# Last-batch tail rescheduled: second LayerNorm of the first token chunk moved to the Scalar engine, per-chunk hidden-layer interleaving, and a reordered start-up on the Vector engine

A Trainium2 kernel in raw Bass, reviewed for correctness before it was run.

## The reference

~~~python
import numpy as np
import jax
import jax.numpy as jnp
def _softmax(x, axis=-1):
    return jax.nn.softmax(x, axis=axis)
def _gelu(x):
    return jax.nn.gelu(x, approximate=True)
def _silu(x):
    return jax.nn.silu(x)
def _sigmoid(x):
    return jax.nn.sigmoid(x)
def _layernorm(x, axis=-1, eps=1e-05):
    m = jnp.mean(x, axis=axis, keepdims=True)
    v = jnp.var(x, axis=axis, keepdims=True)
    return (x - m) / jnp.sqrt(v + eps)
def _scatter_add(tgt, idx, src, axis=0):
    return tgt.at[idx].add(src)
def _segment_sum(src, seg, n):
    return jax.ops.segment_sum(src, seg, n)
kernel_name = 'mk_sandwich_d1_jaxref_r4_552781'
def setup_inputs(seed: int=0):
    np.random.seed(seed)
    _w = jnp.asarray
    def _L0_attn_setup():
        import jax, jax.numpy as jnp
        import numpy as np
        B, S, D, M, TOPK = (4, 512, 256, 4, 2)
        def _linear_scan(x_scan, a):
            def combine(c1, c2):
                a1, x1 = c1
                a2, x2 = c2
                return (a1 * a2, a2 * x1 + x2)
            _, h = jax.lax.associative_scan(combine, (a, x_scan), axis=-2)
            return h
        key = jax.random.key(seed)
        ks = jax.random.split(key, 8)
        s = 1.0 / np.sqrt(D)
        return {'x': jax.random.normal(ks[0], (B, S, D), jnp.float32), 'Wg': jax.random.uniform(ks[1], (M, D, D), jnp.float32, -s, s), 'bg': jax.random.uniform(ks[2], (M, D), jnp.float32, -s, s), 'Wv': jax.random.uniform(ks[3], (M, D, D), jnp.float32, -s, s), 'bv': jax.random.uniform(ks[4], (M, D), jnp.float32, -s, s), 'Wd': jax.random.uniform(ks[5], (M, D, D), jnp.float32, -s, s), 'bd': jnp.ones((M, D), jnp.float32), 'gate_W': jax.random.uniform(ks[6], (D, M), jnp.float32, -s, s)}
    _L0_attn_in = _L0_attn_setup()
    def _L0_ffn_setup():
        import jax, jax.numpy as jnp
        import numpy as np
        B, S, D, H, E = (64, 256, 256, 64, 8)
        EPS = 1e-05
        key = jax.random.key(seed)
        ks = jax.random.split(key, 8)
        x = jax.random.normal(ks[0], (B, S, D), jnp.float32)
        return {'x': x, 'ln_g': jnp.ones((D,), jnp.float32), 'ln_b': jnp.zeros((D,), jnp.float32), 'bn_g': jnp.ones((D,), jnp.float32), 'bn_b': jnp.zeros((D,), jnp.float32), 'bn_mean': jax.random.normal(ks[1], (D,), jnp.float32) * 0.01, 'bn_var': jnp.ones((D,), jnp.float32), 'Wr': jax.random.normal(ks[2], (D, E), jnp.float32) * 0.02, 'br': jnp.zeros((E,), jnp.float32), 'W_down': jax.random.normal(ks[3], (E, D, H), jnp.float32) * 0.02, 'b_down': jnp.zeros((E, H), jnp.float32), 'W_up': jax.random.normal(ks[4], (E, H, D), jnp.float32) * 0.02, 'b_up': jnp.zeros((E, D), jnp.float32)}
    _L0_ffn_in = _L0_ffn_setup()
    _d = {'L0_attn_x': _L0_attn_in['x'], 'L0_attn_Wg': _L0_attn_in['Wg'], 'L0_attn_bg': _L0_attn_in['bg'], 'L0_attn_Wv': _L0_attn_in['Wv'], 'L0_attn_bv': _L0_attn_in['bv'], 'L0_attn_Wd': _L0_attn_in['Wd'], 'L0_attn_bd': _L0_attn_in['bd'], 'L0_attn_gate_W': _L0_attn_in['gate_W'], 'L0_ffn_ln_g': _L0_ffn_in['ln_g'], 'L0_ffn_ln_b': _L0_ffn_in['ln_b'], 'L0_ffn_bn_g': _L0_ffn_in['bn_g'], 'L0_ffn_bn_b': _L0_ffn_in['bn_b'], 'L0_ffn_bn_mean': _L0_ffn_in['bn_mean'], 'L0_ffn_bn_var': _L0_ffn_in['bn_var'], 'L0_ffn_Wr': _L0_ffn_in['Wr'], 'L0_ffn_br': _L0_ffn_in['br'], 'L0_ffn_W_down': _L0_ffn_in['W_down'], 'L0_ffn_b_down': _L0_ffn_in['b_down'], 'L0_ffn_W_up': _L0_ffn_in['W_up'], 'L0_ffn_b_up': _L0_ffn_in['b_up']}
    _x0 = _d['L0_attn_x']
    _d['L0_attn_x'] = jax.random.normal(jax.random.fold_in(jax.random.key(seed), 1), (8, 1024, 256), dtype=_x0.dtype)
    del _x0
    return _d
def reference(L0_attn_x, L0_attn_Wg, L0_attn_bg, L0_attn_Wv, L0_attn_bv, L0_attn_Wd, L0_attn_bd, L0_attn_gate_W, L0_ffn_ln_g, L0_ffn_ln_b, L0_ffn_bn_g, L0_ffn_bn_b, L0_ffn_bn_mean, L0_ffn_bn_var, L0_ffn_Wr, L0_ffn_br, L0_ffn_W_down, L0_ffn_b_down, L0_ffn_W_up, L0_ffn_b_up):
    def _L0_attn_ref(x, Wg, bg, Wv, bv, Wd, bd, gate_W):
        import jax, jax.numpy as jnp
        import numpy as np
        B, S, D, M, TOPK = (4, 512, 256, 4, 2)
        def _linear_scan(x_scan, a):
            def combine(c1, c2):
                a1, x1 = c1
                a2, x2 = c2
                return (a1 * a2, a2 * x1 + x2)
            _, h = jax.lax.associative_scan(combine, (a, x_scan), axis=-2)
            return h
        gate_logits = jnp.einsum('bsd,dm->bsm', x, gate_W)
        top_vals, top_idx = jax.lax.top_k(gate_logits, TOPK)
        weights = jax.nn.softmax(top_vals, axis=-1)
        g = jnp.einsum('bsd,mde->mbse', x, Wg) + bg[:, None, None, :]
        v = jnp.einsum('bsd,mde->mbse', x, Wv) + bv[:, None, None, :]
        d = jnp.einsum('bsd,mde->mbse', x, Wd) + bd[:, None, None, :]
        x_scan = jax.nn.sigmoid(g) * jnp.tanh(v)
        a = 0.001 + 0.998 * jax.nn.sigmoid(d)
        h = _linear_scan(x_scan, a)
        comb = jnp.sum(jax.nn.one_hot(top_idx, M, dtype=x.dtype) * weights[..., None], axis=-2)
        return jnp.einsum('bsm,mbsd->bsd', comb, h)
    def _L0_ffn_ref(x, ln_g, ln_b, bn_g, bn_b, bn_mean, bn_var, Wr, br, W_down, b_down, W_up, b_up):
        import jax, jax.numpy as jnp
        import numpy as np
        B, S, D, H, E = (64, 256, 256, 64, 8)
        EPS = 1e-05
        mu = jnp.mean(x, axis=-1, keepdims=True)
        var = jnp.var(x, axis=-1, keepdims=True)
        z = (x - mu) * jax.lax.rsqrt(var + EPS) * ln_g + ln_b
        z_sent = jnp.mean(z, axis=1)
        z_bn = (z_sent - bn_mean) * jax.lax.rsqrt(bn_var + EPS) * bn_g + bn_b
        probs = jax.nn.softmax(z_bn @ Wr + br, axis=-1)
        idx = jnp.argmax(probs, axis=-1)
        gate = jnp.take_along_axis(probs, idx[:, None], axis=1)[:, 0]
        h = jax.nn.relu(jnp.einsum('bsd,bdh->bsh', z, W_down[idx]) + b_down[idx][:, None, :])
        y = jnp.einsum('bsh,bhd->bsd', h, W_up[idx]) + b_up[idx][:, None, :]
        return y * gate[:, None, None]
    x = L0_attn_x
    x = x + _layernorm(_L0_attn_ref(_layernorm(x, axis=-1), L0_attn_Wg, L0_attn_bg, L0_attn_Wv, L0_attn_bv, L0_attn_Wd, L0_attn_bd, L0_attn_gate_W), axis=-1)
    x = x + _layernorm(_L0_ffn_ref(_layernorm(x, axis=-1), L0_ffn_ln_g, L0_ffn_ln_b, L0_ffn_bn_g, L0_ffn_bn_b, L0_ffn_bn_mean, L0_ffn_bn_var, L0_ffn_Wr, L0_ffn_br, L0_ffn_W_down, L0_ffn_b_down, L0_ffn_W_up, L0_ffn_b_up), axis=-1)
    return x
_drawn_inputs = setup_inputs
def setup_inputs(seed=0):
    import zlib
    import numpy as np
    out = dict(_drawn_inputs(seed))
    spreads = {'L0_attn_bd': (1.0, 0.2),
     'L0_ffn_ln_g': (1.0, 0.2),
     'L0_ffn_ln_b': (0.0, 0.532),
     'L0_ffn_bn_g': (1.0, 0.6),
     'L0_ffn_bn_b': (0.0, 2.0),
     'L0_ffn_bn_var': (1.0, 0.6),
     'L0_ffn_br': (0.0, 0.8),
     'L0_ffn_b_down': (0.0, 0.1),
     'L0_ffn_b_up': (0.0, 0.1)}
    factors = {'L0_attn_bg': 5.764, 'L0_ffn_bn_mean': 64.0, 'L0_ffn_Wr': 8.0}
    for name, (base, spread) in spreads.items():
        noise = np.random.default_rng([zlib.crc32(name.encode()), seed]).standard_normal(out[name].shape)
        drawn = base * np.exp(spread * noise) if base else spread * noise
        out[name] = jnp.asarray(drawn.astype(out[name].dtype))
    for name, factor in factors.items():
        out[name] = (out[name] * factor).astype(out[name].dtype)
    return out
~~~

## The kernel before

This version passed the check below.

Parts that the change does not touch are left out, as marked.

~~~python
from collections import namedtuple
from contextlib import ExitStack
import concourse.bass as bass
from concourse import mybir
ALU = mybir.AluOpType
ACT = mybir.ActivationFunctionType
AX = mybir.AxisListType
F32 = mybir.dt.float32
F16 = mybir.dt.float16
I32 = mybir.dt.int32
P = 128
EPS = 1e-5
X_SCALE = 2.0 ** 11
W_SCALE = 2.0 ** 8
H_SCALE = 2.0 ** 6
Q_W = 1 / (X_SCALE * W_SCALE)
GATE, DECAY, VALUE = range(3)
KINDS = (GATE, DECAY, VALUE)
BANKS = 3
CHUNK = 512
Batch = namedtuple("Batch", "n par cut")
Piece = namedtuple("Piece", "q plane c")
def mixer_kernel(nc, x, Wg, bg, Wv, bv, Wd, bd, gate_W, ln_g, ln_b, bn_g, bn_b, bn_mean, bn_var,
                 Wr, br, W_down, b_down, W_up, b_up, out):
    B, S, D = x.shape
    M = Wg.shape[0]
    E, _, H = W_down.shape
    KT = D // P
    T = S // P
    C = S // CHUNK
    PLANES = M * KT
    EVAC = PLANES * 3 * C
    ADDS = PLANES - KT
    assert KT == 2 and T == 8 and C == 2 and M == 4 and 2 * H == P and EVAC % BANKS == 0
    assert B % 2 == 0 and B >= 4
    BIAS = {GATE: 0, VALUE: PLANES, DECAY: 2 * PLANES}
    LN_G, LN_B, BN_G, BN_B, BN_MEAN, BN_VAR = (3 * PLANES + KT * j for j in range(6))
    B_DOWN = BN_VAR + KT
    VECS = B_DOWN + E
    UP1 = KT * 2 * H
    UP2 = UP1 + D
    HB = UP2 + D
    EXPERT = HB + 2
    x_t = x.rearrange("b (t p) d -> b p t d", p=P)
    out_t = out.rearrange("b (t p) d -> b p t d", p=P)
    comb_dram = nc.dram_tensor("comb_dram", [2, M * S], F32, kind="Internal").ap()
    with ExitStack() as ctx:
        def sb(name, shape, dt=F32):
            return ctx.enter_context(nc.sbuf_tensor(name, shape, dt))
        def sem(name):
            return ctx.enter_context(nc.semaphore(name))
# ... lines 52 to 82 left out
        comb_all = sb("comb_all", [P, M, S])
        carry = sb("carry", [P, PLANES])
        h32 = sb("h32", [P, S])
        up_in1 = sb("up_in1", [P, S], F16)
        up_in2 = sb("up_in2", [P, S], F16)
        down_stage = u_split[:].bitcast(F32).rearrange("p a k (e j) -> p (a k e) j", j=P).rearrange(
            "p (e k) j -> p e k j", k=KT)
        up_stage = resid[:]
        up_bias_stage = acc[:, 1].rearrange("p a (e j) -> p (a e) j", j=D)
        stats = {k: sb("stats_" + k, [P, T, 6]) for k in "xaty"}
        moments = {k: sb("moments_" + k, [P, 5, T]) for k in "xaty"}
        root_in = {k: sb("root_in_" + k, [P, T]) for k in "xaty"}
        root = {k: sb("root_" + k, [P, T]) for k in "xaty"}
        mul_by = {k: sb("mul_by_" + k, [P, T]) for k in "xty"}
        mean = {k: sb("mean_" + k, [P, T]) for k in "xt"}
        add_y = sb("add_y", [P, T])
        shift_a = sb("shift_a", [P, T])
        logit = sb("logit", [P, T, M])
        beats = sb("beats", [P, 6, T])
        rank = sb("rank", [P, T, M])
        chosen = sb("chosen", [P, T, M])
        chosen_logit = sb("chosen_logit", [P, T, M])
        pair_sum = sb("pair_sum", [P, T])
        margin = sb("margin", [P, T, M])
        share = sb("share", [P, T, M])
        comb = sb("comb", [P, M, T])
        comb_rows = sb("comb_rows", [M * T, P])
        u_sums = sb("u_sums", [P, KT, C])
        z_mean = sb("z_mean", [P, 3, KT])
        z_all = sb("z_all", [P, KT, P])
        r8 = sb("r8", [P, 8, E])
        r1 = sb("r1", [P, 8])
        index = sb("index", [P, 1], I32)
        ps_main = ctx.enter_context(nc.psum_tensor("ps_main", [P, BANKS, CHUNK], F32))
        ps_aux = ctx.enter_context(nc.psum_tensor("ps_aux", [P, 4, CHUNK], F32))
        ps_misc = ctx.enter_context(nc.psum_tensor("ps_misc", [P, CHUNK], F32))
# ... lines 119 to 140 left out
        weighed = sem("weighed")
        summed = sem("summed")
        x_loaded = [sem(f"x_loaded{c}") for c in range(C)]
        x_link = sem("x_link")
        x_root_in, x_root, x_scaled = sem("x_root_in"), sem("x_root"), sem("x_scaled")
        x_normed, x_turned = sem("x_normed"), sem("x_turned")
        xh_ready, xl_ready = sem("xh_ready"), sem("xl_ready")
        gates_done, mix_link, margin_ready = sem("gates_done"), sem("mix_link"), sem("margin_ready")
        share_ready, comb_ready, comb_turned = sem("share_ready"), sem("comb_ready"), sem("comb_turned")
        comb_copied, comb_saved = sem("comb_copied"), sem("comb_saved")
        comb_loaded = [sem(f"comb_loaded{m}") for m in range(M)]
        a_turned, a_link, a_root_in, a_root = sem("a_turned"), sem("a_link"), sem("a_root_in"), sem("a_root")
        t_free, t_ready, t_link = sem("t_free"), sem("t_ready"), sem("t_link")
        t_root_in, t_root, t_scaled, u_ready, u_turned = (
            sem("t_root_in"), sem("t_root"), sem("t_scaled"), sem("u_ready"), sem("u_turned"))
        uh_ready, ul_ready = sem("uh_ready"), sem("ul_ready")
        route_link, z_ready, route_done = sem("route_link"), sem("z_ready"), sem("route_done")
        delta_ready, sig_ready, index_ready = sem("delta_ready"), sem("sig_ready"), sem("index_ready")
        index_seen, expert_loaded = sem("index_seen"), sem("expert_loaded")
        down_done, hp_ready = sem("down_done"), sem("hp_ready")
        h_ready, hh_ready = sem("h_ready"), sem("hh_ready")
        up_in_ready, up_done = sem("up_in_ready"), sem("up_done")
        y_link, y_root_in, y_root, out_link = sem("y_link"), sem("y_root_in"), sem("y_root"), sem("out_link")
        y_scaled = sem("y_scaled")
        y_used, y_normed = sem("y_used"), sem("y_normed")
        out_ready, out_stored = sem("out_ready"), sem("out_stored")
        MIX_LINKS, ROUTE_LINKS, STAT_LINKS, OUT_LINKS = 12, 12, 4, 2
        def iterations(eng, run, last):
            def turn(j, r):
                return Batch(2 * j + r, r % 2, False)
            run(turn(0, 0), turn(0, 1), None)
# ... lines 172 to 181 left out
        def tokens(c):
            return slice(0, S) if c is None else chunk(c)
        def tiles(c):
            return range(T) if c is None else range(c * T // C, (c + 1) * T // C)
        def span(c):
            return slice(tiles(c)[0], tiles(c)[-1] + 1)
        def units(c):
            return C if c is None else 1
        def done(b, c=None):
            return C * b.n + (C if c is None else c + 1)
        def pieces(b):
# ... lines 193 to 204 left out
        def states(pc):
            return hid[:, pc.q % 4, tokens(None) if pc.c is None else chunk(pc.q // 4 % 2)]
        def t_rows(b):
            return x_in[:, b.par] if b.cut else resid
        block = ctx.enter_context(nc.Block())
        @block.sync
        def _(sp):
# ... lines 212 to 236 left out
            def store(pv):
                sp.wait_ge(out_ready, done(pv))
                sp.dma_start(out_t[bass.ds(pv.n, 1)].rearrange("a p t d -> p (a t) d"), resid[:]
                             ).then_inc(out_stored, 16)
# ... lines 241 to 277 left out
            def run(bt, nx, pv):
                if pv:
                    sp.wait_ge(t_ready, done(pv))
                load_x(nx)
                if pv:
# ... lines 283 to 294 left out
            def last(bt, pv):
# ... lines 296 to 298 left out
                for c in range(C):
                    sp.wait_ge(out_ready, done(bt, c))
                    sp.dma_start(out_t[bt.n, :, span(c)], t_rows(bt)[:, span(c)]).then_inc(out_stored, 16)
                sp.wait_ge(out_stored, 16 * (B + C - 1))
            iterations(sp, run, last)
        @block.gpsimd
        def _(pool):
# ... lines 306 to 313 left out
            for e in range(E):
                pool.memset(order8[:, e:e + 1], float(E - e)).then_inc(pool_consts, 1)
            def power(key, ready, rooted, b, c=None):
                pool.wait_ge(ready, done(b, c))
                pool.tensor_tensor(root[key][:, span(c)], root_in[key][:, span(c)], neg_half[:, span(c)],
                                   ALU.pow).then_inc(rooted, units(c))
            pool.wait_ge(pool_consts, 2 + M + E)
            for c in range(C):
# ... lines 322 to 335 left out
            def run(bt, nx, pv):
# ... lines 337 to 339 left out
                for p in range(PLANES):
                    if p == 1:
                        if pv:
                            power("a", a_root_in, a_root, pv)
                        else:
                            bn_power()
                    if p == 2 and pv:
                        power("t", t_root_in, t_root, pv)
                    if p == 3:
                        power("x", x_root_in, x_root, nx)
                    multiply(bt, pcs[p])
                    if p == 6 and pv:
                        power("y", y_root_in, y_root, pv)
                    if p >= 3:
                        add(bt, pcs[p - 1])
            def last(bt, pv):
                pcs = pieces(bt)
                add(pv, pieces(pv)[-1])
                for pc in pcs[:-1]:
                    if pc.q == 2:
                        power("a", a_root_in, a_root, pv)
                    multiply(bt, pc)
                    if pc.q == 3:
                        power("t", t_root_in, t_root, pv)
                    if pc.q == 14:
                        power("a", a_root_in, a_root, bt, 0)
                    if pc.q >= 2 and pcs[pc.q - 1].plane >= KT:
                        add(bt, pcs[pc.q - 1])
                    if pc.q == 11:
                        power("y", y_root_in, y_root, pv)
                add(bt, pcs[-2])
                power("t", t_root_in, t_root, bt, 0)
                power("a", a_root_in, a_root, bt, 1)
                power("t", t_root_in, t_root, bt, 1)
                for c in range(C):
                    power("y", y_root_in, y_root, bt, c)
            iterations(pool, run, last)
        @block.scalar
        def _(act):
            first = Batch(0, 0, False)
            def mixer_high(m):
                for kind in KINDS:
                    act.wait_ge(w_loaded[m][kind], 16)
                    act.activation(w_hi[:, 3 * m + kind], w_stage[:, m % 2, kind], ACT.Copy, scale=W_SCALE
                                   ).then_inc(w_hi_ready, 1)
            def high_x(nx, c=None):
                act.wait_ge(x_turned, done(nx, c if nx is first else None))
                for cc in chunks(c):
                    for k in range(KT):
                        act.activation(xh[:, nx.par, k, chunk(cc)], ps_aux[:, KT * cc + k], ACT.Copy
                                       ).then_inc(xh_ready, 1)
            def shares(nx):
                act.wait_ge(margin_ready, nx.n + 1)
                act.activation(share[:], margin[:], ACT.Sigmoid).then_inc(share_ready, 1)
            def evacuate(bt, i, bank, first):
                pc, c, kind = bank
                m, half = divmod(pc.plane, KT)
# ... lines 397 to 406 left out
                act.activation(staged(buf, pc, c), ps_main[:, i % BANKS],
                               ACT.Tanh if kind == VALUE else ACT.Sigmoid,
                               bias=vecs[:, col:col + 1], scale=Q_W).then_inc(main_read, 1)
                if kind == VALUE and c == chunks(pc.c)[-1]:
                    act.wait_ge(main_read, EVAC * bt.n + i)
                    d = staged(decay_s, pc, pc.c)
                    act.activation(d, d, ACT.Copy, bias=0.001, scale=0.998).then_inc(decay_ready, 1)
            def high_u(pv, c=None):
                act.wait_ge(u_turned, done(pv, c if pv.cut else None))
                for cc in chunks(c):
                    for k in range(KT):
                        act.activation(uh[:, k, chunk(cc)], ps_aux[:, KT * cc + k], ACT.Copy,
                                       accum_out=u_sums[:, k, cc:cc + 1]).then_inc(uh_ready, 1)
            def router_sigmoids(pv):
                act.wait_ge(delta_ready, pv.n + 1)
                act.activation(r8[:, 1], r8[:, 0], ACT.Sigmoid)
                act.activation(r8[:, 2], r8[:, 0], ACT.Sigmoid, scale=-1.0).then_inc(sig_ready, 1)
            def hidden_part(pv, c):
                act.wait_ge(down_done, done(pv, c))
                act.activation(h32[H:P, chunk(c)], ps_aux[H:P, 2 + c], ACT.Identity,
                               bias=expert[H:P, HB:HB + 2].bitcast(F32), scale=Q_W * H_SCALE).then_inc(hp_ready, 1)
            def high_h(pv, c):
                act.wait_ge(h_ready, done(pv, c))
                act.activation(up_in1[0:H, chunk(c)], h32[0:H, chunk(c)], ACT.Relu).then_inc(hh_ready, 1)
            act.wait_ge(pool_consts, 2 + M + E)
# ... lines 432 to 434 left out
            act.wait_ge(gw_loaded, 16)
            act.activation(gw[:, :, 0], gw_stage[:], ACT.Copy, scale=W_SCALE).then_inc(gw_hi_ready, 1)
            high_x(first, 1)
            act.wait_ge(vecs_ready, 1)
# ... lines 439 to 458 left out
            def scale_rows(ts):
                for t in ts:
                    act.activation(y_rows[:, t], ps_tok[:, t], ACT.Identity, bias=add_y[:, t:t + 1],
                                   scale=mul_by["y"][:, t:t + 1]).then_inc(y_normed, 1)
            def last(bt, pv):
                for i, bank in enumerate(banks(bt)):
                    if i in (43, 44, 45, 46):
                        act.wait_ge(y_scaled, pv.n + 1)
                        scale_rows((2 * (i - 43), 2 * (i - 43) + 1))
                    if i in (23, 24):
                        high_u(pv, i - 23)
                    if i == 27:
                        router_sigmoids(pv)
                    if i in (34, 35):
                        hidden_part(pv, i - 34)
                    if i in (36, 37):
                        high_h(pv, i - 36)
                    evacuate(bt, i, bank, False)
                for c in range(C):
                    high_u(bt, c)
                router_sigmoids(bt)
                for c in range(C):
                    hidden_part(bt, c)
                for c in range(C):
                    high_h(bt, c)
                for c in range(C):
                    act.wait_ge(y_scaled, B + c)
                    scale_rows(tiles(c))
            iterations(act, run, last)
        @block.vector
        def _(dve):
            def linker(sem_, base, unit=1):
                count = [0]
                def link(ins):
                    count[0] += unit
                    ins.then_inc(sem_, unit)
                    dve.wait_ge(sem_, base + count[0])
                return link
            def chunk_linker(sem_, links, b, c):
                return linker(sem_, C * links * b.n + links * (c or 0), units(c))
            def moments_of(key, rows, link, c=None):
                for t in tiles(c):
                    ins = dve.bn_stats(out=stats[key][:, t], in_=rows(t))
                link(ins)
                even, odd = stats[key][:, span(c), 0:3], stats[key][:, span(c), 3:6]
                mom = moments[key][:, :, span(c)]
                dve.tensor_tensor(mom[:, 0], even[:, :, 1], odd[:, :, 1], ALU.add)
                dve.tensor_tensor(mom[:, 1], even[:, :, 2], odd[:, :, 2], ALU.add)
# ... lines 507 to 513 left out
            def mixer_low(m):
                for kind in KINDS:
                    low_matrix(m, kind)
            def x_moments(nx, c=None):
                for cc in chunks(c):
                    dve.wait_ge(x_loaded[cc], 16 * nx.n + 16)
                moments_of("x", lambda t: x_in[:, nx.par, t], chunk_linker(x_link, STAT_LINKS, nx, c), c)
                dve.tensor_scalar(root_in["x"][:, span(c)], moments["x"][:, 4, span(c)], 1 / D, EPS,
                                  ALU.mult, ALU.add).then_inc(x_root_in, units(c))
            def normalise(key, rows, root_ready, scaled, ready, b, c=None):
                dve.wait_ge(root_ready, done(b, c))
                s = span(c)
                dve.tensor_scalar(mul_by[key][:, s], root[key][:, s], X_SCALE, None, ALU.mult)
                dve.tensor_scalar(mean[key][:, s], moments[key][:, 0, s], 0.5, None, ALU.mult
                                  ).then_inc(scaled, units(c))
                dve.wait_ge(scaled, done(b, c))
                for t in tiles(c):
                    ins = dve.tensor_scalar(normed[:, t], rows[:, t], mean[key][:, t:t + 1],
                                            mul_by[key][:, t:t + 1], ALU.subtract, ALU.mult)
                ins.then_inc(ready, units(c))
            def normalise_x(nx, c=None):
                normalise("x", x_in[:, nx.par], x_root, x_scaled, x_normed, nx, c)
            def normalise_t(pv, c=None):
                normalise("t", t_rows(pv), t_root, t_scaled, u_ready, pv, c)
            def low_x(nx, c=None):
                for cc in chunks(c):
                    for k in range(KT):
                        dve.wait_ge(xh_ready, KT * C * nx.n + KT * cc + k + 1)
                        dve.tensor_tensor(xl[:, nx.par, k, chunk(cc)], ps_aux[:, KT * cc + k],
                                          xh[:, nx.par, k, chunk(cc)], ALU.subtract).then_inc(xl_ready, 1)
            def rank_mixers(nx):
                link = linker(mix_link, MIX_LINKS * nx.n)
                dve.wait_ge(gates_done, nx.n + 1)
                link(dve.tensor_scalar(logit[:], ps_gates[:, :, 0], Q_W, None, ALU.mult))
                link(dve.scalar_tensor_tensor(logit[:], ps_gates[:, :, 1], Q_W, logit[:], ALU.mult, ALU.add))
                b = beats[:].rearrange("p c t -> p t c")
                pairs, at = [], 0
                for d in range(1, M):
                    n = M - d
                    ins = dve.tensor_tensor(b[:, :, at:at + n], logit[:, :, 0:n], logit[:, :, d:M], ALU.is_ge)
# ... lines 554 to 568 left out
            def weights_of(nx):
                dve.wait_ge(share_ready, nx.n + 1)
                dve.tensor_tensor(comb[:].rearrange("p m t -> p t m"), share[:], chosen[:], ALU.mult
                                  ).then_inc(comb_ready, 1)
            def copy_weights(nx, first):
                dve.wait_ge(comb_turned, nx.n + 1)
                if not first:
                    dve.wait_ge(comb_saved, 16 * nx.n)
                dve.tensor_copy(comb_rows[:], ps_comb).then_inc(comb_copied, 1)
            def scan(bt, pc, first):
                dve.wait_ge(decay_ready, PLANES * bt.n + pc.q + 1)
                dve.wait_ge(input_ready, PLANES * bt.n + pc.q + 1)
# ... lines 581 to 608 left out
            def add(bt, pc):
# ... lines 610 to 612 left out
                dve.tensor_tensor(a, a, states(pc), ALU.add).then_inc(summed, 1)
            def a_moments(pv, c=None):
                dve.wait_ge(a_turned, done(pv, c))
                moments_of("a", lambda t: ps_tok[:, t], chunk_linker(a_link, STAT_LINKS, pv, c), c)
                dve.tensor_scalar(root_in["a"][:, span(c)], moments["a"][:, 4, span(c)], 1 / D, EPS,
                                  ALU.mult, ALU.add).then_inc(a_root_in, units(c))
            def residual(pv, c=None):
                dve.wait_ge(a_root, done(pv, c))
                if not pv.cut:
                    dve.wait_ge(t_free, pv.n + 1)
# ... lines 623 to 625 left out
                for t in tiles(c):
                    ins = dve.scalar_tensor_tensor(t_rows(pv)[:, t], ps_tok[:, t], root["a"][:, t:t + 1],
                                                   x_in[:, pv.par, t], ALU.mult, ALU.add)
                ins.then_inc(t_ready, units(c))
            def t_moments(pv, c=None):
                dve.wait_ge(t_ready, done(pv, c))
                moments_of("t", lambda t: t_rows(pv)[:, t], chunk_linker(t_link, STAT_LINKS, pv, c), c)
                dve.tensor_scalar(root_in["t"][:, span(c)], moments["t"][:, 4, span(c)], (1.0 + EPS) / D, EPS * EPS,
                                  ALU.mult, ALU.add).then_inc(t_root_in, units(c))
            def low_u(pv, c=None):
                for cc in chunks(c):
# ... lines 637 to 669 left out
            def join_h(pv, c):
                dve.wait_ge(hp_ready, done(pv, c))
                dve.scalar_tensor_tensor(h32[0:H, chunk(c)], ps_aux[0:H, 2 + c], Q_W * H_SCALE, h32[H:P, chunk(c)],
                                         ALU.mult, ALU.add).then_inc(h_ready, 1)
            def low_h(pv, c=None):
                for cc in chunks(c):
                    dve.wait_ge(hh_ready, done(pv, cc))
                dve.tensor_copy(up_in2[0:H, tokens(c)], up_in1[0:H, tokens(c)])
                dve.scalar_tensor_tensor(up_in1[H:P, tokens(c)], h32[0:H, tokens(c)], 0.0, up_in1[0:H, tokens(c)],
                                         ALU.max, ALU.subtract).then_inc(up_in_ready, units(c))
            def y_moments(pv, c=None):
                dve.wait_ge(up_done, done(pv, c))
                if c != 1:
                    dve.scalar_tensor_tensor(r1[:, 6:7], r1[:, 5:6], 1 / D, r1[:, 5:6], ALU.mult, ALU.mult)
                moments_of("y", lambda t: ps_tok[:, t], chunk_linker(y_link, STAT_LINKS, pv, c), c)
                dve.tensor_scalar(root_in["y"][:, span(c)], moments["y"][:, 4, span(c)], r1[:, 6:7], EPS,
                                  ALU.mult, ALU.add).then_inc(y_root_in, units(c))
            def scale_y(pv, c=None):
                link = chunk_linker(out_link, OUT_LINKS, pv, c)
                s = span(c)
                dve.wait_ge(y_root, done(pv, c))
                link(dve.tensor_scalar(mul_by["y"][:, s], root["y"][:, s], r1[:, 5:6], None, ALU.mult))
                link(dve.scalar_tensor_tensor(add_y[:, s], moments["y"][:, 0, s], -0.5, mul_by["y"][:, s],
                                              ALU.mult, ALU.mult))
                dve.tensor_tensor(add_y[:, s], add_y[:, s], shift_a[:, s], ALU.subtract).then_inc(y_scaled, 1)
            def add_scaled(pv):
                for t in range(T):
                    ins = dve.scalar_tensor_tensor(resid[:, t], ps_tok[:, t], mul_by["y"][:, t:t + 1],
                                                   resid[:, t], ALU.mult, ALU.add)
                ins.then_inc(y_used, 1)
            def shift_out(pv):
                dve.wait_ge(y_used, pv.n + 1)
                dve.wait_ge(y_scaled, pv.n + 1)
                for t in range(T):
                    ins = dve.tensor_scalar(resid[:, t], resid[:, t], add_y[:, t:t + 1], None, ALU.add)
                ins.then_inc(out_ready, C)
            def finish_late(b, c):
                rows = t_rows(b)
                for t in tiles(c):
                    dve.wait_ge(y_normed, T * b.cut + t + 1)
                    ins = dve.tensor_tensor(rows[:, t], y_rows[:, t], rows[:, t], ALU.add)
                ins.then_inc(out_ready, units(c))
            first = Batch(0, 0, False)
            dve.memset(up_in2[H:P, :], 0.0)
            dve.memset(experts[H:P, :, UP2:HB], 0.0).then_inc(rows_zero, 1)
            for c in range(C):
                x_moments(first, c)
            normalise_x(first, 0)
            low_matrix(0, GATE)
            normalise_x(first, 1)
            low_x(first, 0)
            low_matrix(0, DECAY)
            dve.wait_ge(vecs_turned, 1)
            dve.tensor_copy(vecs[:], ps_vecs).then_inc(vecs_ready, 1)
            low_matrix(0, VALUE)
            low_x(first, 1)
            dve.wait_ge(rows_zero, 1)
            for row in (64, 96):
                dve.memset(up_in2[row:row + 1, :], H_SCALE).then_inc(consts, 1)
            dve.wait_ge(gw_hi_ready, 1)
            dve.scalar_tensor_tensor(gw[:, :, 1], gw_stage[:], W_SCALE, gw[:, :, 0], ALU.mult, ALU.subtract
                                     ).then_inc(gw_lo_ready, 1)
            dve.wait_ge(pool_consts, 2 + M + E)
            def prepare_router(link):
                dve.wait_ge(vecs_ready, 1)
                v = {k: vecs[:, c:c + KT] for k, c in (("g", LN_G), ("b", LN_B), ("bg", BN_G), ("bb", BN_B),
# ... lines 736 to 741 left out
                link(dve.tensor_tensor(route_add[:], small[:, 4], v["bb"], ALU.add))
                link(dve.scalar_tensor_tensor(route_mul[:], small[:, 2], 1 / (X_SCALE * S), v["g"], ALU.mult, ALU.mult))
            def prepare_down(link, k):
                dve.wait_ge(experts_loaded, 16 * 8)
# ... lines 746 to 759 left out
            def prepare_biases(link):
# ... lines 761 to 771 left out
                dve.tensor_scalar(experts[:, :, HB:HB + 2].bitcast(F32).rearrange("p e a -> p (e a)"), r8[:, 0],
                                  H_SCALE, None, ALU.mult).then_inc(experts_ready, 1)
            def piece(b, pc, first=False):
                scan(b, pc, first)
                weigh(b, pc)
            def run(bt, nx, pv):
# ... lines 778 to 800 left out
                if pv:
                    route_in(pv)
                    low_u(pv)
                    dve.wait_ge(u_turned, done(pv))
                else:
                    dve.wait_ge(x_turned, C)
# ... lines 807 to 838 left out
            def last(bt, pv):
                pcs = pieces(bt)
                a_moments(pv)
                piece(bt, pcs[0])
                residual(pv)
                piece(bt, pcs[1])
                t_moments(pv)
                piece(bt, pcs[2])
                normalise_t(pv)
                for q in (3, 4, 5):
                    piece(bt, pcs[q])
                route_in(pv)
                piece(bt, pcs[6])
                route_logits(pv)
                low_u(pv)
                piece(bt, pcs[7])
                route_pick(pv)
                for q in (8, 9):
                    piece(bt, pcs[q])
                for c in range(C):
                    join_h(pv, c)
                low_h(pv)
                piece(bt, pcs[10])
                y_moments(pv)
                piece(bt, pcs[11])
                scale_y(pv)
                for q in (12, 13):
                    piece(bt, pcs[q])
                a_moments(bt, 0)
                piece(bt, pcs[14])
                residual(bt, 0)
                multiply(bt, pcs[15])
                piece(bt, pcs[15])
                add(bt, pcs[15])
                t_moments(bt, 0)
                a_moments(bt, 1)
                normalise_t(bt, 0)
                residual(bt, 1)
                t_moments(bt, 1)
                low_u(bt, 0)
                normalise_t(bt, 1)
                route_in(bt)
                low_u(bt, 1)
                route_logits(bt)
                route_pick(bt)
                finish_late(pv, None)
                for c in range(C):
                    join_h(bt, c)
                for c in range(C):
                    low_h(bt, c)
                for c in range(C):
                    y_moments(bt, c)
                for c in range(C):
                    scale_y(bt, c)
                for c in range(C):
                    finish_late(bt, c)
            iterations(dve, run, last)
        @block.tensor
        def _(pe):
            def turn_rows(ready, c):
                for cc in chunks(c):
                    for k in range(KT):
                        for t in tiles(cc):
                            ins = pe.transpose(ps_aux[:, KT * cc + k, tile(t % (T // C))],
                                               normed[:, t, k * P:(k + 1) * P], ident[:])
                ins.then_inc(ready, units(c))
            def turn_x(nx, c=None):
                pe.wait_ge(x_normed, done(nx, c))
                turn_rows(x_turned, c)
            def gates(nx):
# ... lines 909 to 919 left out
            def turn_weights(nx):
                pe.wait_ge(comb_ready, nx.n + 1)
                pe.transpose(ps_comb, comb[:].rearrange("p m t -> p (m t)"), ident[:]).then_inc(comb_turned, 1)
            def product(bt, i, bank, first):
                pc, c, kind = bank
                m, half = divmod(pc.plane, KT)
                if pc.plane == 0 and kind == GATE:
                    pe.wait_ge(xh_ready, KT * C * bt.n + KT * (c + 1))
                    pe.wait_ge(xl_ready, KT * C * bt.n + KT * (c + 1))
                if first and half == 0 and c == 0:
                    pe.wait_ge(w_hi_ready, 3 * m + kind + 1)
                    pe.wait_ge(w_lo_ready, 3 * m + kind + 1)
                if not (first and i < BANKS):
                    pe.wait_ge(main_read, EVAC * bt.n + i - BANKS + 1)
                n = 0
                for k in range(KT):
                    for w, v in ((w_hi, xh), (w_lo, xh), (w_hi, xl)):
                        ins = pe.matmul(ps_main[:, i % BANKS], w[:, 3 * m + kind, k, half * P:(half + 1) * P],
                                        v[:, bt.par, k, chunk(c)], start=(n == 0), stop=(n == 3 * KT - 1))
                        n += 1
                ins.then_inc(main_filled, 1)
            def turn_a(pv, c=None):
                pe.wait_ge(summed, ADDS * pv.n + ADDS * (1 + (c or 0)))
                for t in tiles(c):
                    for k in range(KT):
                        ins = pe.transpose(ps_tok[:, t, k * P:(k + 1) * P], acc[:, pv.par, k, tile(t)], ident[:])
                ins.then_inc(a_turned, units(c))
            def turn_u(pv, c=None):
                pe.wait_ge(u_ready, done(pv, c))
                turn_rows(u_turned, c)
            def route(pv):
                pe.wait_ge(z_ready, pv.n + 1)
                for k in range(KT):
                    ins = pe.matmul(ps_route, z_all[:, k], wr[:, k], start=(k == 0), stop=(k == KT - 1))
                ins.then_inc(route_done, 1)
            def down(pv):
                pe.wait_ge(expert_loaded, 16 * pv.n + 16)
                pe.wait_ge(ul_ready, KT * C * (pv.n + 1))
                for c in range(C):
                    i = 0
                    for k in range(KT):
                        for v in (uh, ul):
                            ins = pe.matmul(ps_aux[:, 2 + c], expert[:, 2 * k * H:(2 * k + 2) * H],
                                            v[:, k, chunk(c)], start=(i == 0), stop=(i == 2 * KT - 1))
                            i += 1
                    ins.then_inc(down_done, 1)
            def up(pv, c=None):
                pe.wait_ge(up_in_ready, done(pv, c))
                for t in tiles(c):
                    pe.matmul(ps_tok[:, t], up_in1[:, tile(t)], expert[:, UP1:UP2], start=True, stop=False)
                    ins = pe.matmul(ps_tok[:, t], up_in2[:, tile(t)], expert[:, UP2:HB], start=False, stop=True)
                ins.then_inc(up_done, units(c))
            first = Batch(0, 0, False)
            pe.wait_ge(ident_ready, 1)
# ... lines 974 to 1017 left out
                    if i == 44:
                        turn_weights(nx)
                    product(bt, i, bank, pv is None)
            def last(bt, pv):
                for i, bank in enumerate(banks(bt)):
                    if i == 8:
                        turn_a(pv)
                    if i == 23:
                        turn_u(pv)
                    if i == 27:
                        route(pv)
                    if i == 35:
                        down(pv)
                    if i == 40:
                        up(pv)
                    if i == 46:
                        pe.wait_ge(y_normed, T // C)
                        turn_a(bt, 0)
                    product(bt, i, bank, False)
                pe.wait_ge(y_normed, T)
                turn_a(bt, 1)
                turn_u(bt, 0)
                turn_u(bt, 1)
                route(bt)
                down(bt)
                for c in range(C):
                    up(bt, c)
            iterations(pe, run, last)
_INS = ["L0_attn_x", "L0_attn_Wg", "L0_attn_bg", "L0_attn_Wv", "L0_attn_bv", "L0_attn_Wd", "L0_attn_bd",
        "L0_attn_gate_W", "L0_ffn_ln_g", "L0_ffn_ln_b", "L0_ffn_bn_g", "L0_ffn_bn_b", "L0_ffn_bn_mean",
        "L0_ffn_bn_var", "L0_ffn_Wr", "L0_ffn_br", "L0_ffn_W_down", "L0_ffn_b_down", "L0_ffn_W_up",
        "L0_ffn_b_up"]
def kernel(**inputs):
# ... lines 1051 to 1055 left out
    for name in _INS:
        a = np.ascontiguousarray(inputs[name])
        arrays[f"in_{name}"] = a
        args.append(nc.dram_tensor(f"in_{name}", a.shape, mybir.dt.from_np(a.dtype), kind="ExternalInput").ap())
    shape = inputs["L0_attn_x"].shape
    args.append(nc.dram_tensor("out", shape, F32, kind="ExternalOutput").ap())
# ... lines 1062 to 1065 left out
~~~

## The change

The change shortens the un-overlapped tail of the last batch and the start-up of the first. In the tail, the Vector engine computes only a factor and a shift for chunk 0 (`scale_t`), and the Scalar engine applies them as `scale * t + bias` while the Vector engine normalises chunk 1. The mixing statistics of both chunks now follow the last scan piece, and the hidden layer runs chunk by chunk so that the up projection of chunk 0 can start earlier. At start-up, chunk 0 of x is normalised and split before the Vector engine normalises chunk 1.

~~~diff
--- before.py
+++ after.py
@@ -94,8 +94,9 @@
         root_in = {k: sb("root_in_" + k, [P, T]) for k in "xaty"}
         root = {k: sb("root_" + k, [P, T]) for k in "xaty"}
         mul_by = {k: sb("mul_by_" + k, [P, T]) for k in "xty"}
         mean = {k: sb("mean_" + k, [P, T]) for k in "xt"}
+        shift_t = sb("shift_t", [P, T])
         add_y = sb("add_y", [P, T])
         shift_a = sb("shift_a", [P, T])
         logit = sb("logit", [P, T, M])
         beats = sb("beats", [P, 6, T])
@@ -152,8 +153,9 @@
         a_turned, a_link, a_root_in, a_root = sem("a_turned"), sem("a_link"), sem("a_root_in"), sem("a_root")
         t_free, t_ready, t_link = sem("t_free"), sem("t_ready"), sem("t_link")
         t_root_in, t_root, t_scaled, u_ready, u_turned = (
             sem("t_root_in"), sem("t_root"), sem("t_scaled"), sem("u_ready"), sem("u_turned"))
+        t_factor, u_first_ready = sem("t_factor"), sem("u_first_ready")
         uh_ready, ul_ready = sem("uh_ready"), sem("ul_ready")
         route_link, z_ready, route_done = sem("route_link"), sem("z_ready"), sem("route_done")
         delta_ready, sig_ready, index_ready = sem("delta_ready"), sem("sig_ready"), sem("index_ready")
         index_seen, expert_loaded = sem("index_seen"), sem("expert_loaded")
@@ -360,18 +362,17 @@
                         power("a", a_root_in, a_root, pv)
                     multiply(bt, pc)
                     if pc.q == 3:
                         power("t", t_root_in, t_root, pv)
-                    if pc.q == 14:
-                        power("a", a_root_in, a_root, bt, 0)
                     if pc.q >= 2 and pcs[pc.q - 1].plane >= KT:
                         add(bt, pcs[pc.q - 1])
                     if pc.q == 11:
                         power("y", y_root_in, y_root, pv)
                 add(bt, pcs[-2])
-                power("t", t_root_in, t_root, bt, 0)
-                power("a", a_root_in, a_root, bt, 1)
-                power("t", t_root_in, t_root, bt, 1)
+                for c in range(C):
+                    power("a", a_root_in, a_root, bt, c)
+                for c in range(C):
+                    power("t", t_root_in, t_root, bt, c)
                 for c in range(C):
                     power("y", y_root_in, y_root, bt, c)
             iterations(pool, run, last)
         @block.scalar
@@ -473,14 +474,18 @@
                         hidden_part(pv, i - 34)
                     if i in (36, 37):
                         high_h(pv, i - 36)
                     evacuate(bt, i, bank, False)
+                act.wait_ge(t_scaled, done(bt, 0))
+                for t in tiles(0):
+                    ins = act.activation(normed[:, t], t_rows(bt)[:, t], ACT.Identity, bias=shift_t[:, t:t + 1],
+                                         scale=mul_by["t"][:, t:t + 1])
+                ins.then_inc(u_first_ready, 1)
                 for c in range(C):
                     high_u(bt, c)
                 router_sigmoids(bt)
                 for c in range(C):
                     hidden_part(bt, c)
-                for c in range(C):
                     high_h(bt, c)
                 for c in range(C):
                     act.wait_ge(y_scaled, B + c)
                     scale_rows(tiles(c))
@@ -534,8 +539,15 @@
             def normalise_x(nx, c=None):
                 normalise("x", x_in[:, nx.par], x_root, x_scaled, x_normed, nx, c)
             def normalise_t(pv, c=None):
                 normalise("t", t_rows(pv), t_root, t_scaled, u_ready, pv, c)
+            def scale_t(b, c):
+                dve.wait_ge(t_root, done(b, c))
+                s = span(c)
+                dve.tensor_scalar(mul_by["t"][:, s], root["t"][:, s], X_SCALE, None, ALU.mult).then_inc(t_factor, 1)
+                dve.wait_ge(t_factor, 1)
+                dve.scalar_tensor_tensor(shift_t[:, s], moments["t"][:, 0, s], -0.5, mul_by["t"][:, s],
+                                         ALU.mult, ALU.mult).then_inc(t_scaled, units(c))
             def low_x(nx, c=None):
                 for cc in chunks(c):
                     for k in range(KT):
                         dve.wait_ge(xh_ready, KT * C * nx.n + KT * cc + k + 1)
@@ -711,14 +723,14 @@
                 ins.then_inc(out_ready, units(c))
             first = Batch(0, 0, False)
             dve.memset(up_in2[H:P, :], 0.0)
             dve.memset(experts[H:P, :, UP2:HB], 0.0).then_inc(rows_zero, 1)
-            for c in range(C):
-                x_moments(first, c)
+            x_moments(first, 0)
             normalise_x(first, 0)
+            x_moments(first, 1)
             low_matrix(0, GATE)
+            low_x(first, 0)
             normalise_x(first, 1)
-            low_x(first, 0)
             low_matrix(0, DECAY)
             dve.wait_ge(vecs_turned, 1)
             dve.tensor_copy(vecs[:], ps_vecs).then_inc(vecs_ready, 1)
             low_matrix(0, VALUE)
@@ -861,31 +873,29 @@
                 piece(bt, pcs[10])
                 y_moments(pv)
                 piece(bt, pcs[11])
                 scale_y(pv)
-                for q in (12, 13):
+                for q in (12, 13, 14):
                     piece(bt, pcs[q])
-                a_moments(bt, 0)
-                piece(bt, pcs[14])
-                residual(bt, 0)
                 multiply(bt, pcs[15])
                 piece(bt, pcs[15])
                 add(bt, pcs[15])
+                a_moments(bt, 0)
+                a_moments(bt, 1)
+                residual(bt, 0)
                 t_moments(bt, 0)
-                a_moments(bt, 1)
-                normalise_t(bt, 0)
                 residual(bt, 1)
+                scale_t(bt, 0)
                 t_moments(bt, 1)
+                normalise_t(bt, 1)
                 low_u(bt, 0)
-                normalise_t(bt, 1)
                 route_in(bt)
                 low_u(bt, 1)
                 route_logits(bt)
                 route_pick(bt)
                 finish_late(pv, None)
                 for c in range(C):
                     join_h(bt, c)
-                for c in range(C):
                     low_h(bt, c)
                 for c in range(C):
                     y_moments(bt, c)
                 for c in range(C):
@@ -944,9 +954,12 @@
                     for k in range(KT):
                         ins = pe.transpose(ps_tok[:, t, k * P:(k + 1) * P], acc[:, pv.par, k, tile(t)], ident[:])
                 ins.then_inc(a_turned, units(c))
             def turn_u(pv, c=None):
-                pe.wait_ge(u_ready, done(pv, c))
+                if c == 0:
+                    pe.wait_ge(u_first_ready, 1)
+                else:
+                    pe.wait_ge(u_ready, C * pv.n + units(c))
                 turn_rows(u_turned, c)
             def route(pv):
                 pe.wait_ge(z_ready, pv.n + 1)
                 for k in range(KT):
@@ -1029,9 +1042,9 @@
                     if i == 35:
                         down(pv)
                     if i == 40:
                         up(pv)
-                    if i == 46:
+                    if i == 47:
                         pe.wait_ge(y_normed, T // C)
                         turn_a(bt, 0)
                     product(bt, i, bank, False)
                 pe.wait_ge(y_normed, T)
~~~

## The check

The check is the build for the chip, then a run in the instruction-level simulator with its race detector on. The run must end, and the outputs must be finite and agree with the reference within bounds. The ways it can end:

A. it passes
B. a data race: two accesses to the same memory (SBUF, PSUM or DRAM) that nothing orders, a PSUM bank conflict among them
C. a semaphore race: a wait that different increments can meet, or an increment or clear that is not ordered with a wait and can change what the wait sees
D. deadlock or hang: instructions wait on each other for ever, whether the build finds the cycle, the simulator stops, or the run times out
E. NaN or inf turns up in an output or on the way
F. wrong values: finite, but they differ from the reference by more than the check allows
G. a read of memory that was never written or still holds another tile's data, or an access out of bounds
H. the build refuses the kernel: no space, an operand or instruction that the hardware rules do not allow, or a check of the builder such as low-precision accumulation
I. the chip stops the program with an error

## The review, before the run

Values below use B=8, C=2, T=8 and KT=2. The last batch has n=7 and `cut` set, so its `t_rows` is `x_in[:, 1]`.

**Semaphore counts**
- `t_scaled`: batches 0..6 add C each, giving 14. `scale_t(bt, 0)` makes 15, which is what `act.wait_ge(t_scaled, done(bt, 0))` needs. `normalise_t(bt, 1)` makes 16 and waits for 16. All increments come from the Vector engine in order.
- `u_ready`: 14 after batch 6. Chunk 0 no longer increments it, so `normalise_t(bt, 1)` makes 15. `turn_u` for c=1 waits for `C * pv.n + units(c)` = 15. For c=None the formula gives 2n+2, as before.
- `u_first_ready` and `t_factor` are each incremented once and waited for at 1. `scale_t` has a single call.
- `u_turned` still reaches 15 and 16, which `high_u(bt, c)` expects.

**Data written by the Scalar engine**
- `normed[:, 0..3]` was last read by `turn_u(pv)`. The Scalar engine has passed `u_turned` >= 14 in `high_u(pv, ...)`. The Vector engine writes only tiles 4..7 meanwhile.
- `mul_by["t"]` is complete before `shift_t`, through `dve.wait_ge(t_factor, 1)`. `shift_t` carries the `t_scaled` increment, so both are visible to the Scalar engine.
- `x_in[:, 1, 0..3]` is written by `residual(bt, 0)`, whose `t_ready` the Vector engine waits for in `t_moments`. `finish_late` overwrites it only after `y_normed`, far down the same chain.

**PSUM**
`ps_tok` must share the four banks of `ps_aux`, since `ps_main`, `ps_aux` and `ps_misc` already take all eight. Chunk 0 then has banks 0 and 1, chunk 1 has banks 2 and 3.
- `turn_a(bt, 0)` at i=47 waits for `y_normed` >= 4, produced at Scalar steps 43 and 44. `turn_a(bt, 1)` waits for 8.
- `turn_u(bt, 0)` overwrites banks 0 and 1 after `u_first_ready`, which follows `residual(bt, 0)`. `turn_u(bt, 1)` follows `residual(bt, 1)`.
- `up(bt, 0)` may now overlap `hidden_part(bt, 1)`. It writes banks 0 and 1 while the latter reads bank 3. `up(bt, 1)` waits for `up_in_ready` = 16, after every read of banks 2 and 3.

**Deadlock**
- Tail: both `a_moments` calls precede `residual(bt, 0)`, and Pool runs both "a" powers before the "t" powers. `t_moments(bt, 0)` precedes the `scale_t` that needs its root.
- `a_moments(bt, 0)` now follows piece 15, which needs bank 47. The Tensor engine issues `turn_a(bt, 0)` just before that product, and it needs only earlier work.
- Piece 14 still precedes `multiply(bt, pcs[15])`, so mixed Pool and Vector increments of `input_ready` cannot satisfy the wrong scan.
- Hidden layer: `hidden_part(0)`, `join_h(0)`, `high_h(0)`, `low_h(0)`, then chunk 1. Both engines use that order, and the waits of 15 then 16 are met.
- Start-up: `low_x(first, 0)` needs `xh_ready` 1 and 2, hence `x_turned` 1 and `x_normed` 1. Nothing visible on that path needs `normalise_x(first, 1)`.

**Buffers and numerics**
`up_in1`, `up_in2` and `h32` are split by chunk columns, so `up(bt, 0)` reads nothing that chunk 1 writes. `moments["t"][:, 0]` is the sum of two half-row means, so -0.5 times it times the factor is the correct bias. The Trainium skill's ScalarE page describes scale and bias as one fused multiply-add in fp32, so the difference is rounding only. `scale_rows` already uses Identity with per-partition bias and scale.

**Least trust**
The start-up order deserves the least trust, because the early lines of the Scalar, Tensor and Pool programs are not shown. If chunk 0's transpose or its `high_x` waited for chunk 1, the new order would hang. The visible `high_x(first, 1)` and per-chunk `turn_x` argue against this. An unseen wait on `u_ready` expecting 16 would also hang. `shift_t` adds 32 bytes of data per partition, an unlikely overflow.

A 88%, B 4%, C 1%, D 4%, E 0.5%, F 1%, G 0.5%, H 0.9%, I 0.1%.

Forecast: A.

## The result

The version passed the check.

## An earlier try

An earlier version of this change failed with a semaphore race:

~~~text
SemaphoreRace: DVE (I-3070) increments semaphore 172:u_ready from 15 to 16 and is not ordered after PE (I-5293)'s wait for it >= 15, which can be met by Activation (I-1584) (incremented it to 15) and also by this update: on hardware the wait may pass after either.
~~~

From that version to this one:

~~~diff
--- before.py
+++ after.py
@@ -148,19 +148,19 @@
         xh_ready, xl_ready = sem("xh_ready"), sem("xl_ready")
         gates_done, mix_link, margin_ready = sem("gates_done"), sem("mix_link"), sem("margin_ready")
         share_ready, comb_ready, comb_turned = sem("share_ready"), sem("comb_ready"), sem("comb_turned")
         comb_copied, comb_saved = sem("comb_copied"), sem("comb_saved")
         comb_loaded = [sem(f"comb_loaded{m}") for m in range(M)]
         a_turned, a_link, a_root_in, a_root = sem("a_turned"), sem("a_link"), sem("a_root_in"), sem("a_root")
         t_free, t_ready, t_link = sem("t_free"), sem("t_ready"), sem("t_link")
         t_root_in, t_root, t_scaled, u_ready, u_turned = (
             sem("t_root_in"), sem("t_root"), sem("t_scaled"), sem("u_ready"), sem("u_turned"))
-        t_factor = sem("t_factor")
+        t_factor, u_first_ready = sem("t_factor"), sem("u_first_ready")
         uh_ready, ul_ready = sem("uh_ready"), sem("ul_ready")
         route_link, z_ready, route_done = sem("route_link"), sem("z_ready"), sem("route_done")
         delta_ready, sig_ready, index_ready = sem("delta_ready"), sem("sig_ready"), sem("index_ready")
         index_seen, expert_loaded = sem("index_seen"), sem("expert_loaded")
         down_done, hp_ready = sem("down_done"), sem("hp_ready")
         h_ready, hh_ready = sem("h_ready"), sem("hh_ready")
         up_in_ready, up_done = sem("up_in_ready"), sem("up_done")
         y_link, y_root_in, y_root, out_link = sem("y_link"), sem("y_root_in"), sem("y_root"), sem("out_link")
         y_scaled = sem("y_scaled")
@@ -357,28 +357,27 @@
             def last(bt, pv):
                 pcs = pieces(bt)
                 add(pv, pieces(pv)[-1])
                 for pc in pcs[:-1]:
                     if pc.q == 2:
                         power("a", a_root_in, a_root, pv)
                     multiply(bt, pc)
                     if pc.q == 3:
                         power("t", t_root_in, t_root, pv)
-                    if pc.q == 14:
-                        power("a", a_root_in, a_root, bt, 0)
                     if pc.q >= 2 and pcs[pc.q - 1].plane >= KT:
                         add(bt, pcs[pc.q - 1])
                     if pc.q == 11:
                         power("y", y_root_in, y_root, pv)
                 add(bt, pcs[-2])
-                power("t", t_root_in, t_root, bt, 0)
-                power("a", a_root_in, a_root, bt, 1)
-                power("t", t_root_in, t_root, bt, 1)
+                for c in range(C):
+                    power("a", a_root_in, a_root, bt, c)
+                for c in range(C):
+                    power("t", t_root_in, t_root, bt, c)
                 for c in range(C):
                     power("y", y_root_in, y_root, bt, c)
             iterations(pool, run, last)
         @block.scalar
         def _(act):
             first = Batch(0, 0, False)
             def mixer_high(m):
                 for kind in KINDS:
                     act.wait_ge(w_loaded[m][kind], 16)
@@ -474,19 +473,19 @@
                     if i in (34, 35):
                         hidden_part(pv, i - 34)
                     if i in (36, 37):
                         high_h(pv, i - 36)
                     evacuate(bt, i, bank, False)
                 act.wait_ge(t_scaled, done(bt, 0))
                 for t in tiles(0):
                     ins = act.activation(normed[:, t], t_rows(bt)[:, t], ACT.Identity, bias=shift_t[:, t:t + 1],
                                          scale=mul_by["t"][:, t:t + 1])
-                ins.then_inc(u_ready, 1)
+                ins.then_inc(u_first_ready, 1)
                 for c in range(C):
                     high_u(bt, c)
                 router_sigmoids(bt)
                 for c in range(C):
                     hidden_part(bt, c)
                     high_h(bt, c)
                 for c in range(C):
                     act.wait_ge(y_scaled, B + c)
                     scale_rows(tiles(c))
@@ -871,24 +870,24 @@
                 for c in range(C):
                     join_h(pv, c)
                 low_h(pv)
                 piece(bt, pcs[10])
                 y_moments(pv)
                 piece(bt, pcs[11])
                 scale_y(pv)
                 for q in (12, 13, 14):
                     piece(bt, pcs[q])
-                a_moments(bt, 0)
                 multiply(bt, pcs[15])
                 piece(bt, pcs[15])
                 add(bt, pcs[15])
+                a_moments(bt, 0)
+                a_moments(bt, 1)
                 residual(bt, 0)
-                a_moments(bt, 1)
                 t_moments(bt, 0)
                 residual(bt, 1)
                 scale_t(bt, 0)
                 t_moments(bt, 1)
                 normalise_t(bt, 1)
                 low_u(bt, 0)
                 route_in(bt)
                 low_u(bt, 1)
                 route_logits(bt)
@@ -950,19 +949,22 @@
                         n += 1
                 ins.then_inc(main_filled, 1)
             def turn_a(pv, c=None):
                 pe.wait_ge(summed, ADDS * pv.n + ADDS * (1 + (c or 0)))
                 for t in tiles(c):
                     for k in range(KT):
                         ins = pe.transpose(ps_tok[:, t, k * P:(k + 1) * P], acc[:, pv.par, k, tile(t)], ident[:])
                 ins.then_inc(a_turned, units(c))
             def turn_u(pv, c=None):
-                pe.wait_ge(u_ready, done(pv, c))
+                if c == 0:
+                    pe.wait_ge(u_first_ready, 1)
+                else:
+                    pe.wait_ge(u_ready, C * pv.n + units(c))
                 turn_rows(u_turned, c)
             def route(pv):
                 pe.wait_ge(z_ready, pv.n + 1)
                 for k in range(KT):
                     ins = pe.matmul(ps_route, z_all[:, k], wr[:, k], start=(k == 0), stop=(k == KT - 1))
                 ins.then_inc(route_done, 1)
             def down(pv):
                 pe.wait_ge(expert_loaded, 16 * pv.n + 16)
                 pe.wait_ge(ul_ready, KT * C * (pv.n + 1))
~~~

## Which parts matter

Each of these was run through the same check:

- the change without its part at lines 887 to 1033 (from `for c in range(C):`) of the kernel before: failed with a data race ("RaceCondition: Single-core race (core 0) / READ(normed) without proper synchronization with prior op WRITE(normed) which is Activation instruction #589, but this READ is only synchronized with Activation instructions through #588. / Prior Instruction I-1581 : ACT Activation wait:S[t_scaled]>=15 out=[dt.float32@normed_set:[[2048, 128], [1, 256]]] in=[dt.float32@x_in_set+2048:[[4096, 128], [1, 256]], dt.float32@shift_t_set:[[8, 128], [1, 1]], dt.float32@mul_by_t_set:[[8, 128], [1, 1]], 0] func=ActivationFunctionType.Identity ")

## Why

The version passed. The shown evidence bears mainly on one place, the hand-over of `normed` from two engines to the Tensor engine.

**Two writers, two semaphores.** In the tail, the Scalar engine writes tiles 0..3 of `normed`, and `normalise_t(bt, 1)` on the Vector engine writes tiles 4..7. Nothing orders these two writers: after `t_scaled` reaches 15, each goes on alone. Batches 0..6 leave `u_ready` at 14.

- Chunk 0 is announced by `ins.then_inc(u_first_ready, 1)`, whose only increment this is. The Tensor engine reads after `pe.wait_ge(u_first_ready, 1)`.
- Chunk 1 takes `u_ready` from 14 to 15. The wait is `pe.wait_ge(u_ready, C * pv.n + units(c))`, which is 2·7 + 1 = 15. For whole batches the same line gives 2n + 2, as before.

The earlier try let the Scalar engine increment `u_ready` too. Then either engine could bring it to 15, and the tool reported that the wait "can be met by Activation (I-1584) (incremented it to 15) and also by this update".

The run without the edits at lines 887 to 1033 shows the harm. There `turn_u(bt, 0)` still waits for `u_ready` at `done(pv, c)` = 15, and `normalise_t(bt, 1)` alone meets that. The tool found a read of `normed` not ordered after the Scalar write that carries `wait:S[t_scaled]>=15`. That version's chunk 1 wait of 16 had no increment left to meet it. The race was reported first, so this hang is not run.

**Inputs of the Scalar step.** `shift_t` is computed after `dve.wait_ge(t_factor, 1)`, and its own increment takes `t_scaled` to 15. Both operands are therefore complete when `act.wait_ge(t_scaled, done(bt, 0))` passes. `t_scaled` later goes to 16, but both increments come from the Vector engine in order. Dropping the `t_factor` wait would leave a same-engine read after write unordered, which the Trainium skill's VectorE page says can read stale data; not run.

**Reuse of `normed`.** The Tensor engine last read tiles 0..3 in `turn_u(pv)`. The Scalar engine has already waited for that batch's `u_turned` in `high_u(pv, i - 23)`.

**Order of powers and moments.** On Pool, `add(bt, pcs[-2])` now precedes both "a" powers of `bt`. On Vector, `add(bt, pcs[15])` precedes both `a_moments` calls of `bt`. Had `power("a", a_root_in, a_root, bt, 0)` stayed at `pc.q == 14`, Pool would wait there for `a_moments(bt, 0)`, with its last adds behind it. Vector would reach `a_moments(bt, 0)` only after its own last add. If that add waits for a Pool add, this is a cycle. Its waits are left out and the variant is not run.

**PSUM.** `ps_main`, `ps_aux` and `ps_misc` fill eight banks, so the four-bank `ps_tok` must share `ps_aux`.

- `up(bt, 0)` writes banks 0 and 1, while `hidden_part(bt, 1)` and `join_h(bt, 1)` read bank 3.
- `up(bt, 1)` waits for `up_in_ready` 16, after `low_h(bt, 1)`.

**Numerics.** `moments["t"][:, 0]` is a sum of two half-row means, so -0.5 times it times `mul_by["t"]` equals minus mean times factor. A missing 0.5 or sign would give wrong values; not run.

**Not settled.** The left-out part contained three edits together: the `low_h` loop, `turn_u`, and `i == 47`. Its failure is explained by `turn_u`; it says nothing about the other two alone. The start-up order is shown by the overall pass, with no run of its own.

## On a chip

The pass gives no chip timing, so the shorter tail and start-up are unmeasured. For chunk 0 of the last batch the Scalar engine now applies scale and bias by one fused multiply-add, as the review cites, and agreement with the simulator's rounding there is not shown. By the skill's PSUM page, engines in different banks do not collide, and by the code the new overlap of `up(bt, 0)` with the bank 3 reads is in different banks.

## The review in hindsight

The forecast was right. The deciding step was the count in "Semaphore counts". `u_ready` stands at 14, "Chunk 0 no longer increments it, so `normalise_t(bt, 1)` makes 15", and the c=1 wait is 15. Together with a single-use `u_first_ready`, that is how this version differs from both failing ones at the place the tool reported; each of them differs in other lines too.

One real gap remains. The review checked that the numbers met, but for `u_ready` it did not say why chunk 0 needs its own semaphore. For `t_scaled` it noted that all increments come from one engine in order. The same remark on `u_ready` would have named what rules out the hazard: two unordered engines incrementing one counter that a wait reads at 15.

It gave the least trust to the start-up order. Both failing runs lie at the `u_ready` hand-over in the tail. Its worry about the start-up rested on lines left out above, and the pass closed it. Its worry about an unseen wait on `u_ready` expecting 16 is closed by the same pass.

## What to carry to other kernels

When work moves from one engine to another, list every engine that increments each semaphore on its path. If two engines that nothing orders both increment it, an intermediate count does not say which of them finished, even though the totals agree; give each producer its own semaphore. Then recompute every wait on the old semaphore, since it now receives fewer increments. Moving only the producer, without the consumer's wait, turned up as a data race on the buffer itself.
